# Gated linear attention and top-two routed experts added to the input

A Trainium2 kernel in raw Bass for eight cores, and a series of changes to it. Each change is traced through the code, then its result is given.

Each core takes one sequence of 2048 tokens by 1024 features, normalises it in 16 tiles, and keeps it transposed in `xnT` and as rows in `xn_d`. Key projections pass through an exponential with per-block maxima and are combined with values into `kv_sb`; queries read that, and the gated result goes to `zT`. A router picks two experts per token, and a table in `tab_d` lists the tokens of each of 56 expert tiles, which are gathered, multiplied by `we` and stored in `eo_d`; tiles 4 to 6 of an expert run only if its count reaches them. A last loop adds the input, the output projection and the two gathered expert rows. Python `Lane` objects record the steps of the five engines, and a token passed to a step makes its lane first wait for the semaphore count of a lane or a DMA, unless it has already waited for as much.

## The inputs

The reference program's inputs, by name, type and shape, before any split over the cores:

~~~text
L0_attn_x: float32 [8, 2048, 1024]
L0_attn_w_qkv: float32 [3072, 1024]
L0_attn_b_qkv: float32 [3072]
L0_attn_w_g1: float32 [64, 1024]
L0_attn_b_g1: float32 [64]
L0_attn_w_g2: float32 [1024, 64]
L0_attn_b_g2: float32 [1024]
L0_attn_w_out: float32 [1024, 1024]
L0_attn_b_out: float32 [1024]
L0_attn_ln_g: float32 [1024]
L0_attn_ln_b: float32 [1024]
L0_ffn_Wr: float32 [8, 1024]
L0_ffn_We: float32 [8, 1024, 1024]
~~~

## The kernel

This version passes the check below.

~~~python
import contextlib
import numpy as np
import concourse.bass as bass
import concourse.mybir as mybir
from concourse.bass_utils import run_bass_kernel_spmd
F32 = mybir.dt.float32
BF16 = mybir.dt.bfloat16
U32 = mybir.dt.uint32
I32 = mybir.dt.int32
AF = mybir.ActivationFunctionType
ALU = mybir.AluOpType
AX = mybir.AxisListType
T = 2048
D = 1024
HC = 8
NT = 16
NB = 4
E = 8
CAP = 769
ET = 7
SE = ET * 128
NSLOT = E * SE
NJE = E * ET
EPS = 1e-5
class Count:
    def __init__(self, sem):
        self.sem = sem
        self.n = 0
    def up(self, k):
        self.n += k
        return (self, self.n)
class Lane:
    def __init__(self, sem):
        self.count = Count(sem)
        self.steps = []
        self.passed = {}
    def after(self, *toks):
        for tok in toks:
            if tok is None:
                continue
            c, v = tok
            if self.passed.get(c, 0) < v:
                self.passed[c] = v
                self.steps.append((None, c, v))
    def run(self, make, *toks, sig=True):
        self.after(*toks)
        if not sig:
            self.steps.append((make, None, 0))
            return None
        self.steps.append((make, self.count, 1))
        return self.count.up(1)
    def move(self, slot, out, in_, *toks):
        self.after(*toks)
        self.steps.append((lambda eng: eng.dma_start(out=out, in_=in_), slot, 16))
        return slot.up(16)
    @contextlib.contextmanager
    def when(self, key, floor):
        outer, known, at = self.steps, dict(self.passed), {}
        self.steps = []
        yield
        for make, c, v in self.steps:
            if make is not None and c is not None:
                at[c] = at.get(c, 0) + v
        skip = [(c, c.n - k, k) for c, k in at.items()]
        outer.append((("when", key, floor, self.steps, skip), None, 0))
        self.steps = outer
        self.passed = known
    def play(self, eng, steps=None, vals=None):
        for make, c, v in (self.steps if steps is None else steps):
            if make is None:
                eng.wait_ge(c.sem, v)
            elif isinstance(make, tuple) and make[0] == "read":
                vals = [eng.value_load(make[1][0:1, k:k + 1]) for k in range(E)]
            elif isinstance(make, tuple):
                _, key, floor, body, skip = make
                with eng.If(vals[key] > floor):
                    self.play(eng, body, vals)
                with eng.Else():
                    for d, base, k in skip:
                        if base > 0:
                            eng.wait_ge(d.sem, base)
                        eng.sem_inc(d.sem, k)
            elif c is None:
                make(eng)
            else:
                make(eng).then_inc(c.sem, v)
def build_nc():
    nc = bass.Bass("TRN2", target_bir_lowering=False)
    def din(n, s):
        return nc.dram_tensor(n, s, F32, kind="ExternalInput").ap()
    x_tm = din("x_tm", [T, D])
    wq_t = din("wq_t", [D, D])
    wk_t = din("wk_t", [D, D])
    wv_t = din("wv_t", [D, D])
    wo_t = din("wo_t", [D, D])
    wg1_t = din("wg1_t", [D, 64])
    wg2_t = din("wg2_t", [64, D])
    wr_t = din("wr_t", [D, E])
    we = din("we", [E, D, D])
    bq_d = din("bq_d", [128, HC])
    bk_d = din("bk_d", [128, HC])
    bg1_d = din("bg1_d", [64, 1])
    bg2_d = din("bg2_d", [128, HC])
    bv_d = din("bv_d", [128, D])
    bo_d = din("bo_d", [128, D])
    gam_d = din("gam", [128, HC])
    bet_d = din("bet", [128, HC])
    ltri_d = din("ltri", [128, 128])
    ident_d = din("ident", [128, 128])
    y = nc.dram_tensor("y", [T, D], F32, kind="ExternalOutput").ap()
    xn_d = nc.dram_tensor("xn_d", [T, D], BF16, kind="Internal").ap()
    tab_d = nc.dram_tensor("tab_d", [NSLOT + 128, 1], U32, kind="Internal").ap()
    eo_d = nc.dram_tensor("eo_d", [NSLOT + 128, D], BF16, kind="Internal").ap()
    with contextlib.ExitStack() as ctx:
        def sb(n, s, d):
            return ctx.enter_context(nc.sbuf_tensor(n, s, d))
        def counter(n):
            return Count(ctx.enter_context(nc.semaphore(n)))
        xnt = sb("xnt", [128, NT * D], BF16)
        vq = sb("vq", [128, NT * D], BF16)
        stage = sb("stage", [128, NT * D], BF16)
        wring = [sb(f"wr{i}", [128, HC * D], BF16) for i in range(3)]
        wlate = sb("wlate", [128, 2 * HC * D], BF16)
        wsl = [w[:] for w in wring] + [wlate[:, 0:HC * D], wlate[:, HC * D:2 * HC * D]]
        wv3 = [w.rearrange("p (c o) -> p c o", c=HC) for w in wsl]
        xnT = xnt[:].rearrange("p (c t) -> p c t", c=HC)
        zT = xnT
        v_sb = vq[:].rearrange("p (n d) -> p n d", n=NT)
        qT = vq[:].rearrange("p (c t) -> p c t", c=HC)
        def cut(region, at, n, d=BF16):
            k = 2 if d == F32 else 1
            a = region[:, at // 2: at // 2 + n * k]
            return a.bitcast(d) if d != BF16 else a
        KB = 1024
        xf = [cut(wlate, (16 + i * 4) * KB, D, F32) for i in range(4)]
        xhi = [cut(stage, i * 2 * KB, D) for i in range(4)]
        lo = [cut(stage, (8 + i * 2) * KB, D) for i in range(2)]
        xloT = [cut(stage, (12 + i * 2) * KB, D).rearrange("p (c k) -> p c k", c=HC)
                for i in range(2)]
        xnf = [cut(stage, (16 + i * 4) * KB, D, F32) for i in range(2)]
        nil = cut(stage, 30 * KB, D)
        xg = [cut(stage, i * 2 * KB, D) for i in range(4)]
        xgT = [cut(stage, (8 + i * 2) * KB, D).rearrange("p (c k) -> p c k", c=HC)
               for i in range(3)]
        eo = [cut(stage, (14 + i * 2) * KB, D) for i in range(3)]
        n_sb = [cut(stage, (20 + i * 2) * KB, D) for i in range(4)]
        gate = [cut(stage, (28 + i) * KB, 512) for i in range(2)]
        t1 = [cut(stage, (30 + i) * KB, 512) for i in range(2)]
        xb = [cut(vq, i * 4 * KB, D, F32) for i in range(5)]
        g0 = [cut(vq, (20 + i * 2) * KB, D) for i in range(2)]
        g1 = [cut(vq, (24 + i * 2) * KB, D) for i in range(2)]
        bo_sb = cut(vq, 28 * KB, D, F32)
        bv_sb = sb("bv_sb", [128, D], F32)
        gh = sb("gh", [64, T], BF16)
        wg1_sb = sb("wg1_sb", [128, HC, 64], BF16)
        wg2_sb = sb("wg2_sb", [64, D], BF16)
        wr_f = sb("wr_f", [128, HC, E], F32)
        wr_hl = sb("wr_hl", [128, HC, 2 * E], BF16)
        ident = sb("ident_sb", [128, 128], BF16)
        ltri = sb("ltri_sb", [128, 128], BF16)
        ones = sb("ones", [128, 128], BF16)
        bq_sb = sb("bq_sb", [128, HC], F32)
        bk_sb = sb("bk_sb", [128, HC], F32)
        bg1_sb = sb("bg1_sb", [64, 1], F32)
        bg2_sb = sb("bg2_sb", [128, HC], F32)
        gam_sb = sb("gam_sb", [128, HC], F32)
        bet_sb = sb("bet_sb", [128, HC], F32)
        eps_sb = sb("eps_sb", [128, 1], F32)
        half_sb = sb("half_sb", [128, 1], F32)
        bst = sb("bst", [128, 2, 2, 6], F32)
        mv = sb("mv", [128, 2, 2], F32)
        sd = sb("sd", [128, 2], F32)
        rs = sb("rs", [128, 2], F32)
        nmr = sb("nmr", [128, 2], F32)
        eT = [sb(f"eT{i}", [128, 512], BF16) for i in range(3)]
        e_sb = [sb(f"e_sb{i}", [128, 512], BF16) for i in range(2)]
        kv_sb = sb("kv_sb", [128, HC, 128], BF16)
        kacc = sb("kacc", [128, 128], F32)
        nm = sb("nm", [128, 32], F32)
        nb = sb("nb", [128, 32], F32)
        zs = sb("zs", [128, 32], F32)
        mn = sb("mn", [128, HC], F32)
        sbs = sb("sbs", [128, 32], F32)
        zw = sb("zw", [128, 4], F32)
        zt = sb("zt", [128, 1], F32)
        rz = sb("rz", [128, 1], F32)
        sr = sb("sr", [128, 4], F32)
        lr2 = sb("lr2", [128, NT, 2 * E], F32)
        lg = sb("lg", [128, NT, E], F32)
        mx = sb("mx", [128, NT, 8], F32)
        mi = sb("mi", [128, NT, 8], U32)
        ef = sb("ef", [128, 2, NT], F32)
        io_i = sb("io_i", [128, E], I32)
        io_f = sb("io_f", [128, E], F32)
        oh = sb("oh", [128, 2, NT * E], F32)
        hb = sb("hb", [128, NT * E], BF16)
        dd = sb("dd", [128, NT], F32)
        ex = sb("ex", [128, NT], F32)
        wt = sb("wt", [128, 2, NT], F32)
        ctmp = sb("ctmp", [128, 2, NT * E], F32)
        cpos = sb("cpos", [128, NT * E], F32)
        pos = sb("pos", [128, 2, NT], F32)
        over = sb("over", [128, 2, NT], F32)
        slot_f = sb("slot_f", [128, 2, NT], F32)
        away = sb("away", [128, 2, NT], F32)
        slot = sb("slot", [128, 2 * NT], U32)
        pz_i = sb("pz_i", [128, 2], I32)
        pz_f = sb("pz_f", [128, 2], F32)
        tid = sb("tid", [128, NT], I32)
        pos_i = sb("pos_i", [128, 2 * NT], I32)
        prow = sb("prow", [128, 2 * NT], I32)
        pcol = sb("pcol", [128, 2 * NT], I32)
        trow_f = sb("trow_f", [128, 2, NT], F32)
        tcol_f = sb("tcol_f", [128, 2, NT], F32)
        trow = sb("trow", [128, 2 * NT], U32)
        tabs = sb("tabs", [128, NJE], U32)
        tz = sb("tz", [128, NJE + 1], U32)
        cnt_i = sb("cnt_i", [128, E], I32)
        with nc.psum_tensor("PS", [128, 4096], F32) as PS:
            bank = [PS[:, 512 * b: 512 * (b + 1)] for b in range(8)]
            bankh = [b.bitcast(BF16) for b in bank]
            btok = [None] * 8
            PE = Lane(ctx.enter_context(nc.semaphore("s_pe")))
            DV = Lane(ctx.enter_context(nc.semaphore("s_dv")))
            AC = Lane(ctx.enter_context(nc.semaphore("s_ac")))
            GP = Lane(ctx.enter_context(nc.semaphore("s_gp")))
            SP = Lane(ctx.enter_context(nc.semaphore("s_sp")))
            def mm(out, l, r, start, stop, *toks, sig=False):
                return PE.run(lambda e: e.matmul(out, l, r, start=start, stop=stop),
                              *toks, sig=sig)
            def tr(out, in_, *toks, sig=False):
                return PE.run(lambda e: e.transpose(out, in_, ident[:]), *toks, sig=sig)
            def act(out, in_, func, *toks, bias=0.0, scale=1.0, acc=None):
                if acc is None:
                    return AC.run(lambda e: e.activation(out, in_, func, bias=bias, scale=scale),
                                  *toks)
                return AC.run(lambda e: e.activation(out, in_, func, bias=bias, scale=scale,
                                                     accum_out=acc), *toks)
            def tcopy(lane, out, in_, *toks):
                if lane is AC:
                    return AC.run(lambda e: e.copy(out, in_), *toks)
                return lane.run(lambda e: e.tensor_copy(out, in_), *toks)
            def tt(lane, out, a, b, op, *toks):
                return lane.run(lambda e: e.tensor_tensor(out, a, b, op), *toks)
            def ts(lane, out, a, s1, op0, s2, op1, *toks):
                if op1 is None:
                    return lane.run(lambda e: e.tensor_scalar(out, a, s1, None, op0=op0), *toks)
                return lane.run(lambda e: e.tensor_scalar(out, a, s1, s2, op0=op0, op1=op1),
                                *toks)
            def stt(lane, out, a, s, b, op0, op1, *toks):
                return lane.run(lambda e: e.scalar_tensor_tensor(out, a, s, b, op0=op0, op1=op1),
                                *toks)
            def mset(lane, out, v, *toks):
                return lane.run(lambda e: e.memset(out, v), *toks)
            c_small = counter("c_small")
            c_smal2 = counter("c_smal2")
            c_x = [counter(f"c_x{i}") for i in range(4)]
            c_w = [counter(f"c_w{i}") for i in range(5)]
            c_wb = counter("c_wb")
            c_xd = [counter(f"c_xd{i}") for i in range(4)]
            def load_x(t, *toks):
                return SP.move(c_x[t % 4], xf[t % 4], x_tm[128 * t:128 * (t + 1), :], *toks)
            x_tok = {t: load_x(t) for t in range(4)}
            for dst, src in ((wr_f[:], wr_t.rearrange("(c p) e -> p c e", p=128)),
                             (bk_sb[:], bk_d), (bq_sb[:], bq_d), (bg1_sb[:], bg1_d),
                             (bg2_sb[:], bg2_d), (gam_sb[:], gam_d), (bet_sb[:], bet_d),
                             (bv_sb[:], bv_d)):
                t_small = AC.move(c_small, dst, src)
            mset(DV, eps_sb[:], EPS)
            mset(DV, half_sb[:], -0.5)
            mset(DV, ones[:], 1.0)
            t_const = mset(DV, kv_sb[:], 0.0)
            t_zero = AC.move(counter("c_zero"), eo_d[NSLOT:NSLOT + 128, :],
                             kv_sb[:].rearrange("p c k -> p (c k)"), t_const)
            GP.move(c_smal2, ident[:], ident_d)
            GP.move(c_smal2, ltri[:], ltri_d)
            tk = {}
            t_sm2 = GP.move(c_smal2, wr_hl[:, :, 0:E], wr_t.rearrange("(c p) e -> p c e", p=128))
            def w_half(slot, src, h, *toks):
                return GP.move(c_w[slot] if h == 0 else c_wb, wv3[slot][:, :, 512 * h:512 * (h + 1)],
                               src.rearrange("(c p) o -> p c o", p=128)[:, :, 512 * h:512 * (h + 1)],
                               *toks)
            def w_load(slot, src, *toks):
                return GP.move(c_w[slot], wv3[slot], src.rearrange("(c p) o -> p c o", p=128), *toks)
            t_wv = [w_half(0, wv_t, 0), w_half(0, wv_t, 1)]
            GP.run(lambda e: e.iota(io_i[:], [[1, E]], base=0, channel_multiplier=0))
            GP.run(lambda e: e.iota(pz_i[:], [[0, 2]], base=NSLOT, channel_multiplier=1))
            t_iota = GP.run(lambda e: e.iota(tid[:], [[128, NT]], base=0, channel_multiplier=1))
            t_tz = mset(GP, tz[:], 0)
            t_nil = mset(GP, nil, 0.0)
            tk["tab0"] = SP.move(counter("c_tz"), tab_d.rearrange("(p j) o -> p (j o)", p=128),
                                 tz[:], t_tz)
            t_wk = w_load(1, wk_t)
            c_wg = counter("c_wg")
            GP.move(c_wg, wg1_sb[:], wg1_t.rearrange("(c p) o -> p c o", p=128))
            t_wg = GP.move(c_wg, wg2_sb[:], wg2_t)
            t_wq = w_load(2, wq_t)
            t_wrlo = tt(DV, wr_hl[:, :, E:2 * E], wr_f[:], wr_hl[:, :, 0:E], ALU.subtract,
                        t_small, t_sm2)
            tcopy(DV, io_f[:], io_i[:], t_iota)
            t_iof = tcopy(DV, pz_f[:], pz_i[:])
            stat = {}
            xnf_tok = {}
            hi_tok = {}
            lo_tok = {}
            evh = {}
            evl = {}
            trl = {}
            trh = {}
            xd_tok = {}
            rt = {}
            v_tok = {}
            def h_stats(t):
                s = t % 2
                b0 = DV.run(lambda e: e.bn_stats(bst[:, s, 0, :], xf[t % 4][:, 0:512]),
                            x_tok[t], stat.get(t - 2))
                b1 = DV.run(lambda e: e.bn_stats(bst[:, s, 1, :], xf[t % 4][:, 512:1024]))
                m = DV.run(lambda e: e.bn_aggr(mv[:, s, :], bst[:, s, :, :].rearrange(
                    "p a b -> p (a b)")), b1)
                q = act(sd[:, s:s + 1], mv[:, s, 1:2], AF.Sqrt, m, t_const,
                        bias=eps_sb[:, 0:1])
                r = DV.run(lambda e: e.reciprocal(rs[:, s:s + 1], sd[:, s:s + 1]), q)
                n = ts(DV, nmr[:, s:s + 1], mv[:, s, 0:1], rs[:, s:s + 1], ALU.mult,
                       -1.0, ALU.mult, r)
                xnf_tok[t] = act(xnf[s], xf[t % 4], AF.Identity, n, lo_tok.get(t - 2),
                                 bias=nmr[:, s:s + 1], scale=rs[:, s:s + 1])
                stat[t] = xnf_tok[t]
                if t + 4 < NT:
                    x_tok[t + 4] = load_x(t + 4, xnf_tok[t])
            def h_hi(t):
                hi_tok[t] = tcopy(DV, xhi[t % 4], xnf[t % 2], xnf_tok[t], trh.get(t - 4),
                                  lo_tok.get(t - 4), xd_tok.get(t - 4))
                lo_tok[t] = tt(GP, lo[t % 2], xnf[t % 2], xhi[t % 4], ALU.subtract,
                               hi_tok[t], trl.get(t - 2))
                xd_tok[t] = SP.move(c_xd[t % 4], xn_d[128 * t:128 * (t + 1), :], xhi[t % 4],
                                    hi_tok[t])
            def h_trans(t, src, b, dst, tok, after):
                for c in range(HC):
                    p = tr(bankh[b][:, 128 * c:128 * (c + 1)], src[:, 128 * c:128 * (c + 1)],
                           tok, btok[b], t_sm2, sig=(c == HC - 1))
                btok[b] = tcopy(DV, dst, bankh[b].rearrange("p (c k) -> p c k", c=HC), p, after)
                return p, btok[b]
            def h_v(t):
                for h in range(2):
                    b = 3 + 2 * (t % 2) + h
                    for c in range(HC):
                        p = mm(bank[b], xnT[:, c, 128 * t:128 * (t + 1)],
                               wv3[0][:, c, 512 * h:512 * (h + 1)], c == 0, c == HC - 1,
                               t_wv[h], evh[t], btok[b], sig=(c == HC - 1))
                    v_tok[t] = btok[b] = tcopy(AC, v_sb[:, t, 512 * h:512 * (h + 1)], bank[b], p)
            def h_router(t):
                lgt = bank[7][:, 16 * t:16 * (t + 1)]
                for c in range(HC):
                    mm(lgt, xnT[:, c, 128 * t:128 * (t + 1)], wr_hl[:, c, :], c == 0, False,
                       t_wrlo)
                for c in range(HC):
                    rt[t] = mm(lgt[:, 0:E], xloT[t % 2][:, c, :], wr_hl[:, c, 0:E], False,
                               c == HC - 1, evl[t], sig=(c == HC - 1))
            h_stats(0)
            for s in range(NT + 1):
                if s + 1 < NT:
                    h_stats(s + 1)
                if s < NT:
                    h_hi(s)
                if s >= 1:
                    trl[s - 1], evl[s - 1] = h_trans(s - 1, lo[(s - 1) % 2], 2, xloT[(s - 1) % 2],
                                                     lo_tok[s - 1], rt.get(s - 3))
                    h_v(s - 1)
                if s < NT:
                    trh[s], evh[s] = h_trans(s, xhi[s % 4], s % 2, xnT[:, :, 128 * s:128 * (s + 1)],
                                        hi_tok[s], None)
                if s >= 1:
                    h_router(s - 1)
            t_xnT = evh[NT - 1]
            t_head_pe = rt[NT - 1]
            t_head_lo = evl[NT - 1]
            route = []
            def piece(f):
                route.append(f)
            def r_logits():
                a = tcopy(DV, lr2[:].rearrange("p n e -> p (n e)"), bank[7][:, 0:256], rt[NT - 1])
                btok[7] = a
                tk["lg"] = tt(DV, lg[:], lr2[:, :, 0:E], lr2[:, :, E:2 * E], ALU.add, a)
            piece(r_logits)
            def r_top(lo_t, hi_t):
                def f():
                    for t in range(lo_t, hi_t):
                        tk["mx"] = DV.run(lambda e, t=t: e.max(mx[:, t, :], lg[:, t, :]), tk["lg"])
                    for t in range(lo_t, hi_t):
                        tk["mi"] = DV.run(lambda e, t=t: e.max_index(mi[:, t, :], mx[:, t, :],
                                                                     lg[:, t, :]), tk["mx"])
                return f
            for q in range(4):
                piece(r_top(4 * q, 4 * q + 4))
            def r_onehot():
                for k in range(2):
                    a = tcopy(DV, ef[:, k, :], mi[:, :, k], tk["mi"])
                    tk["oh"] = tt(DV, oh[:, k, :].rearrange("p (n e) -> p n e", e=E),
                                  ef[:, k, :].rearrange("p (n o) -> p n o", o=1).broadcast_to(
                                      [128, NT, E]),
                                  io_f[:].rearrange("p (o e) -> p o e", o=1).broadcast_to(
                                      [128, NT, E]), ALU.is_equal, a, t_iof)
                tk["hb"] = tt(DV, hb[:], oh[:, 0, :], oh[:, 1, :], ALU.add, tk["oh"])
                tk["dd"] = tt(DV, dd[:], mx[:, :, 1], mx[:, :, 0], ALU.subtract)
            piece(r_onehot)
            def r_count():
                mm(bank[7][:, 0:128], ltri[:], hb[:], True, False, tk["hb"], btok[7], t_const)
                for s in range(1, NT):
                    p = mm(bank[7][:, 8 * s:128], ones[:], hb[:, 0:128 - 8 * s], False, s == NT - 1,
                           sig=(s == NT - 1))
                e = act(ex[:], dd[:], AF.Exp, tk["dd"])
                for s in range(NT):
                    q = mm(bank[7][:, 128:128 + E], ones[:], hb[:, 8 * s:8 * s + 8], s == 0,
                           s == NT - 1, sig=(s == NT - 1))
                tk["cp"] = tcopy(DV, cpos[:], bank[7][:, 0:128], p, q)
                btok[7] = tk["cnt"] = tcopy(DV, cnt_i[:], bank[7][:, 128:128 + E], q)
                a = ts(DV, wt[:, 0, :], ex[:], 1.0, ALU.add, None, None, e)
                a = DV.run(lambda e: e.reciprocal(wt[:, 0, :], wt[:, 0, :]), a)
                tk["wt"] = tt(DV, wt[:, 1, :], ex[:], wt[:, 0, :], ALU.mult, a)
            piece(r_count)
            def away_to(of, c, b):
                d = ts(DV, away[:], of[:], -1.0, ALU.mult, pz_f[:, 0:1], ALU.add, c, t_iof)
                d = tt(DV, away[:], away[:], over[:], ALU.mult, d, b)
                tk["aw"] = tt(DV, of[:], of[:], away[:], ALU.add, d)
                return of[:]
            def r_table():
                p3 = "p k n -> p (k n)"
                a = tcopy(DV, pos_i[:], pos[:].rearrange(p3), tk["pos"])
                b = DV.run(lambda e: e.tensor_single_scalar(pcol[:], pos_i[:], 7,
                                                            ALU.arith_shift_right), a)
                a = DV.run(lambda e: e.tensor_single_scalar(prow[:], pos_i[:], 127,
                                                            ALU.bitwise_and), a)
                a = tcopy(DV, trow_f[:].rearrange(p3), prow[:], a)
                b = tcopy(DV, tcol_f[:].rearrange(p3), pcol[:], b)
                b = stt(DV, tcol_f[:], ef[:], float(ET), tcol_f[:], ALU.mult, ALU.add, b)
                a = stt(DV, trow_f[:], trow_f[:], float(NJE), tcol_f[:], ALU.mult, ALU.add, a, b)
                tk["ti"] = tcopy(DV, trow[:], away_to(trow_f, a, tk["ov"]).rearrange(p3), tk["aw"])
            def r_slots():
                for k in range(2):
                    tk["ct"] = tt(DV, ctmp[:, k, :], oh[:, k, :], cpos[:], ALU.mult, tk["cp"])
                a = DV.run(lambda e: e.reduce_sum(
                    pos[:].rearrange("p k n -> p (k n)"),
                    ctmp[:].rearrange("p k (n e) -> p (k n) e", e=E), axis=AX.X), tk["ct"])
                tk["pos"] = a
                b = tk["ov"] = ts(DV, over[:], pos[:], float(CAP), ALU.is_ge, None, None, a)
                c = stt(DV, slot_f[:], ef[:], float(SE), pos[:], ALU.mult, ALU.add)
                tk["si"] = tcopy(DV, slot[:], away_to(slot_f, c, b).rearrange("p k n -> p (k n)"),
                                 tk["aw"])
            piece(r_slots)
            c_sc = counter("c_sc")
            def r_scatter():
                t_tab0 = tk["tab0"]
                for t in range(NT):
                    for k in range(2):
                        GP.after(tk["ti"], t_tab0)
                        col = k * NT + t
                        GP.steps.append((lambda e, t=t, col=col: e.indirect_dma_start(
                            out=tab_d, out_offset=bass.IndirectOffsetOnAxis(
                                ap=trow[:, col:col + 1], axis=0),
                            in_=tid[:, t:t + 1].bitcast(U32), in_offset=None), c_sc, 16))
                        tk["sc"] = c_sc.up(16)
                tk["tab"] = SP.move(counter("c_tab"), tabs[:],
                                    tab_d[0:NSLOT, :].rearrange("(p j) o -> p (j o)", p=128),
                                    tk["sc"])
            piece(r_table)
            piece(r_scatter)
            c_ez = counter("c_ez")
            for e in range(E):
                tk["ez"] = SP.move(
                    c_ez, eo_d[e * SE + 512:(e + 1) * SE, :].rearrange("(k p) d -> p k d", p=128),
                    nil.rearrange("p (o d) -> p o d", o=1).broadcast_to([128, ET - 4, D]),
                    t_nil, stat[NT - 1])
            t_v = v_tok[NT - 1]
            NJ = HC * NB
            nb_tok = {}
            ex_tok = {}
            et_tok = {}
            kv_pe = {}
            kf_tok = {}
            for b in range(8):
                pass
            def k_proj(j):
                ch, b = j // NB, j % NB
                bk = j % 3
                for c in range(HC):
                    p = mm(bank[bk], wv3[1][:, c, 128 * ch:128 * (ch + 1)],
                           xnT[:, c, 512 * b:512 * (b + 1)], c == 0, c == HC - 1,
                           t_wk, t_xnT, btok[bk], sig=(c == HC - 1))
                a = DV.run(lambda e: e.tensor_reduce(nm[:, j:j + 1], bank[bk], AX.X, ALU.max,
                                                     negate=True), p)
                nb_tok[j] = ts(DV, nb[:, j:j + 1], nm[:, j:j + 1], bk_sb[:, ch:ch + 1],
                               ALU.subtract, bk_sb[:, ch:ch + 1], ALU.add, a, t_small)
                ex_tok[j] = act(eT[j % 3][:], bank[bk], AF.Exp, nb_tok[j], kv_tr.get(j - 3),
                                bias=nb[:, j:j + 1], acc=zs[:, j:j + 1])
                btok[bk] = ex_tok[j]
            kv_tr = {}
            def k_trans(j):
                bk = 3 + j % 2
                for i in range(4):
                    p = tr(bankh[bk][:, 128 * i:128 * (i + 1)], eT[j % 3][:, 128 * i:128 * (i + 1)],
                           ex_tok[j], btok[bk], sig=(i == 3))
                kv_tr[j] = p
                et_tok[j] = btok[bk] = tcopy(DV, e_sb[j % 2][:], bankh[bk][:, 0:512], p,
                                             kv_pe.get(j - 2))
            def k_kv(j):
                ch, b = j // NB, j % NB
                bk = 5 + ch % 2
                for i in range(4):
                    p = mm(bank[bk][:, 128 * b:128 * (b + 1)], e_sb[j % 2][:, 128 * i:128 * (i + 1)],
                           v_sb[:, 4 * b + i, 128 * ch:128 * (ch + 1)], i == 0, i == 3,
                           et_tok[j], t_v, btok[bk] if b == 0 else None, sig=(i == 3))
                kv_pe[j] = p
                if b == NB - 1:
                    k_final(ch, bk, p)
            def k_final(ch, bk, p):
                q = slice(NB * ch, NB * ch + NB)
                a = DV.run(lambda e: e.tensor_reduce(mn[:, ch:ch + 1], nm[:, q], AX.X, ALU.min),
                           kf_tok.get(ch - 1))
                s = act(sbs[:, q], nm[:, q], AF.Exp, a, bias=mn[:, ch:ch + 1], scale=-1.0)
                a = tt(DV, zw[:], sbs[:, q], zs[:, q], ALU.mult, s)
                a = DV.run(lambda e: e.reduce_sum(zt[:], zw[:], axis=AX.X), a)
                a = DV.run(lambda e: e.reciprocal(rz[:], zt[:]), a)
                a = ts(DV, sr[:], sbs[:, q], rz[:, 0:1], ALU.mult, None, None, a)
                a = ts(DV, kacc[:], bank[bk][:, 0:128], sr[:, 0:1], ALU.mult, None, None, a, p)
                for b in range(1, NB):
                    a = stt(DV, kacc[:], bank[bk][:, 128 * b:128 * (b + 1)], sr[:, b:b + 1],
                            kacc[:], ALU.mult, ALU.add, a)
                btok[bk] = a
                for h in range(2):
                    r = slice(64 * h, 64 * h + 64)
                    kf_tok[ch] = tt(DV, kv_sb[r, ch, r], kacc[r, r],
                                    bv_sb[r, 128 * ch + 64 * h:128 * ch + 64 * h + 64], ALU.add,
                                    a, t_zero, t_small)
            for j in range(NJ + 3):
                if j < NJ:
                    k_proj(j)
                if 2 <= j < NJ + 2:
                    k_trans(j - 2)
                if j >= 3:
                    k_kv(j - 3)
                if route and j >= 1:
                    route.pop(0)()
            t_kv = kf_tok[HC - 1]
            q_tok = {}
            for j in range(NJ):
                oc, b = j // NB, j % NB
                bk = j % 4
                for c in range(HC):
                    p = mm(bank[bk], wv3[2][:, c, 128 * oc:128 * (oc + 1)],
                           xnT[:, c, 512 * b:512 * (b + 1)], c == 0, c == HC - 1,
                           t_wq, btok[bk], sig=(c == HC - 1))
                q_tok[j] = btok[bk] = act(qT[:, oc, 512 * b:512 * (b + 1)], bank[bk], AF.Silu, p,
                                          bias=bq_sb[:, oc:oc + 1])
            t_q = q_tok[NJ - 1]
            g_tok = {}
            for b in range(NB):
                bk = 4 + b % 2
                for c in range(HC):
                    p = mm(bank[bk][0:64, :], wg1_sb[:, c, :], xnT[:, c, 512 * b:512 * (b + 1)],
                           c == 0, c == HC - 1, t_wg, btok[bk], sig=(c == HC - 1))
                g_tok[b] = btok[bk] = ts(DV, gh[:, 512 * b:512 * (b + 1)], bank[bk][0:64, :],
                                         bg1_sb[:, 0:1], ALU.add, None, None, p, t_small)
            t_xn_free = p
            t_we = {}
            we_free = {}
            def load_we(e, slot, *toks):
                t_we[e] = w_load(slot, we[e:e + 1, :, :].rearrange("e a b -> (e a) b"), *toks)
            wslot = {}
            order = [3, 4, 0, 1, 2]
            for e in range(E):
                wslot[e] = order[e % 5]
            load_we(0, 3)
            load_we(1, 4, stat[NT - 1])
            load_we(2, 0, v_tok[NT - 1])
            load_we(3, 1, kv_pe[NJ - 1])
            load_we(4, 2, t_xn_free)
            DV.after(tk["ez"])
            SP.after(tk["ez"])
            n_tok = {}
            ntr = {}
            at_stat = {}
            z_tok = None
            gi = 0
            zsig = {}
            zmul = {}
            def a_out(t):
                b, i, s = t // 4, t % 4, t % 2
                for h in range(2):
                    bk = 2 * s + h
                    for c in range(4):
                        ch = 4 * h + c
                        p = mm(bank[bk][:, 128 * c:128 * (c + 1)], qT[:, ch, 128 * t:128 * (t + 1)],
                               kv_sb[:, ch, :], True, True, t_q, t_kv, btok[bk], sig=(c == 3))
                    m = DV.run(lambda e, h=h, bk=bk: e.bn_stats(bst[:, s, h, :], bank[bk]), p)
                m = DV.run(lambda e: e.bn_aggr(mv[:, s, :], bst[:, s, :, :].rearrange(
                    "p a b -> p (a b)")), m, at_stat.get(t - 2))
                a = ts(DV, sd[:, s:s + 1], mv[:, s, 1:2], EPS, ALU.add, None, None, m)
                r = tt(GP, rs[:, s:s + 1], sd[:, s:s + 1], half_sb[:], ALU.pow, a)
                n = ts(DV, nmr[:, s:s + 1], mv[:, s, 0:1], rs[:, s:s + 1], ALU.mult,
                       -1.0, ALU.mult, r)
                n_tok[t] = act(n_sb[i], PS[:, 1024 * s:1024 * (s + 1)], AF.Identity, n,
                               ntr.get(b - 1), lo_tok[NT - 1], t_head_pe, bias=nmr[:, s:s + 1], scale=rs[:, s:s + 1])
                at_stat[t] = n_tok[t]
                btok[2 * s] = btok[2 * s + 1] = n_tok[t]
                return p
            for b in range(NB):
                for i in range(4):
                    t_qfree = a_out(4 * b + i)
                for c in range(HC):
                    bk = 4 + gi % 2
                    g2 = gi % 2
                    p = mm(bank[bk], wg2_sb[0:64, 128 * c:128 * (c + 1)],
                           gh[:, 512 * b:512 * (b + 1)], True, True, g_tok[NB - 1], btok[bk],
                           sig=True)
                    zsig[gi] = btok[bk] = act(gate[g2], bank[bk], AF.Sigmoid, p, zmul.get(gi - 2),
                                              bias=bg2_sb[:, c:c + 1])
                    bk = 6 + gi % 2
                    for i in range(4):
                        p = tr(bankh[bk][:, 128 * i:128 * (i + 1)], n_sb[i][:, 128 * c:128 * (c + 1)],
                               n_tok[4 * b + i], btok[bk], sig=(i == 3))
                    ntr[b] = p
                    btok[bk] = ts(DV, t1[g2], bankh[bk][:, 0:512], gam_sb[:, c:c + 1], ALU.mult,
                                  bet_sb[:, c:c + 1], ALU.add, p, zmul.get(gi - 2))
                    zmul[gi] = tt(DV, zT[:, c, 512 * b:512 * (b + 1)], t1[g2], gate[g2], ALU.mult,
                                  btok[bk], zsig[gi], t_xn_free)
                    gi += 1
            t_z = zmul[gi - 1]
            c_xg = [counter(f"c_xg{i}") for i in range(4)]
            c_eo = [counter(f"c_eo{i}") for i in range(3)]
            xg_tok = {}
            xtr = {}
            xgt_tok = {}
            mo_pe = {}
            eo_tok = {}
            st_tok = {}
            def row0(j):
                return (j // ET) * SE + (j % ET) * 128
            lanes = (PE, DV, AC, SP)
            for lane in lanes:
                lane.after(tk["cnt"])
                lane.steps.append((("read", cnt_i), None, 0))
            SURE = 4
            @contextlib.contextmanager
            def tile(j, *on):
                with contextlib.ExitStack() as st:
                    if j % ET >= SURE:
                        for lane in on:
                            st.enter_context(lane.when(j // ET, 128 * (j % ET)))
                    yield
            def m_load(j):
                m_load_now(j)
            def m_trans(j):
                with tile(j, PE, AC):
                    m_trans_now(j)
            def m_out(j):
                with tile(j, PE, DV, AC, SP):
                    p = m_out_now(j)
                e = j // ET
                if j % ET == ET - 1:
                    if e + 5 < E:
                        load_we(e + 5, wslot[e], p)
                    elif e + 5 == E:
                        tk["wo_slot"] = wslot[e]
                        tk["wo"] = w_load(wslot[e], wo_t, p)
            def m_load_now(j):
                GP.after(tk["tab"], xg_tok.get(j - 4), xtr.get(j - 4), *[xd_tok[t] for t in range(NT - 4, NT)])
                GP.steps.append((lambda e: e.indirect_dma_start(
                    out=xg[j % 4], out_offset=None, in_=xn_d,
                    in_offset=bass.IndirectOffsetOnAxis(ap=tabs[:, j:j + 1], axis=0)),
                    c_xg[j % 4], 16))
                xg_tok[j] = c_xg[j % 4].up(16)
            def m_trans_now(j):
                bk = j % 2
                for c in range(HC):
                    p = tr(bankh[bk][:, 128 * c:128 * (c + 1)], xg[j % 4][:, 128 * c:128 * (c + 1)],
                           xg_tok[j], btok[bk], sig=(c == HC - 1))
                xtr[j] = p
                xgt_tok[j] = btok[bk] = tcopy(AC, xgT[j % 3],
                                              bankh[bk].rearrange("p (c k) -> p c k", c=HC), p,
                                              mo_pe.get(j - 3))
            def m_out_now(j):
                e = j // ET
                for h in range(2):
                    bk = 2 + 2 * (j % 3) + h
                    for c in range(HC):
                        p = mm(bank[bk], xgT[j % 3][:, c, :],
                               wv3[wslot[e]][:, c, 512 * h:512 * (h + 1)], c == 0, c == HC - 1,
                               t_we[e], xgt_tok[j], btok[bk], sig=(c == HC - 1))
                    lane = DV if h == 0 else AC
                    eo_tok[(j, h)] = btok[bk] = tcopy(lane, eo[j % 3][:, 512 * h:512 * (h + 1)],
                                                      bank[bk], p, st_tok.get(j - 3))
                mo_pe[j] = p
                st_tok[j] = SP.move(c_eo[j % 3], eo_d[row0(j):row0(j) + 128, :], eo[j % 3],
                                    eo_tok[(j, 0)], eo_tok[(j, 1)])
                return p
            for j in range(4):
                m_load(j)
            m_trans(0)
            for j in range(NJE):
                if j + 1 < NJE:
                    m_trans(j + 1)
                if j + 4 < NJE:
                    m_load(j + 4)
                m_out(j)
            t_st = [st_tok[NJE - 1], st_tok[NJE - 2], st_tok[NJE - 3]]
            c_xb = [counter(f"c_xb{i}") for i in range(5)]
            c_g0 = [counter(f"c_g0{i}") for i in range(2)]
            c_g1 = [counter(f"c_g1{i}") for i in range(2)]
            c_y = [counter(f"c_y{i}") for i in range(5)]
            t_bo = SP.move(counter("c_bo"), bo_sb, bo_d, t_qfree)
            xb_tok = {}
            xo_tok = {}
            ga = {}
            gb = {}
            r1 = {}
            y_tok = {}
            fin = {}
            def gather(done, dst, col, *toks):
                GP.after(*toks)
                GP.steps.append((lambda e: e.indirect_dma_start(
                    out=dst, out_offset=None, in_=eo_d,
                    in_offset=bass.IndirectOffsetOnAxis(ap=slot[:, col:col + 1], axis=0)),
                    done, 16))
                return done.up(16)
            def o_fetch(t):
                xb_tok[t] = SP.move(c_xb[t % 5], xb[t % 5], x_tm[128 * t:128 * (t + 1), :],
                                    t_qfree, y_tok.get(t - 5))
                ga[t] = gather(c_g0[t % 2], g0[t % 2], t, t_qfree, tk["si"], t_zero, *t_st,
                               r1.get((t - 2, 0)))
                gb[t] = gather(c_g1[t % 2], g1[t % 2], NT + t, r1.get((t - 2, 1)))
                xo_tok[t] = tt(GP, xb[t % 5], xb[t % 5], bo_sb, ALU.add, xb_tok[t], t_bo)
            def o_sum(t):
                a = stt(DV, xb[t % 5], g0[t % 2], wt[:, 0, t:t + 1], xb[t % 5], ALU.mult, ALU.add,
                        ga[t], xo_tok[t], tk["wt"])
                r1[(t, 0)] = a
                r1[(t, 1)] = stt(DV, xb[t % 5], g1[t % 2], wt[:, 1, t:t + 1], xb[t % 5], ALU.mult,
                                 ALU.add, gb[t], a)
            o_fetch(0)
            o_fetch(1)
            for t in range(NT):
                o_sum(t)
                if t + 2 < NT:
                    o_fetch(t + 2)
                s = t % 4
                for h in range(2):
                    bk = 2 * s + h
                    for c in range(HC):
                        p = mm(bank[bk], zT[:, c, 128 * t:128 * (t + 1)],
                               wv3[tk["wo_slot"]][:, c, 512 * h:512 * (h + 1)], c == 0, c == HC - 1,
                               tk["wo"], t_z, btok[bk], sig=(c == HC - 1))
                a = tt(DV, xb[t % 5], PS[:, 1024 * s:1024 * (s + 1)], xb[t % 5], ALU.add,
                       p, r1[(t, 1)])
                btok[2 * s] = btok[2 * s + 1] = a
                y_tok[t] = AC.move(c_y[t % 5], y[128 * t:128 * (t + 1), :], xb[t % 5], a)
            for t in range(NT - 5, NT):
                AC.after(y_tok[t])
            with nc.Block() as block:
                @block.tensor
                def _(eng):
                    PE.play(eng)
                @block.vector
                def _(eng):
                    DV.play(eng)
                @block.scalar
                def _(eng):
                    AC.play(eng)
                @block.sync
                def _(eng):
                    SP.play(eng)
                @block.gpsimd
                def _(eng):
                    GP.play(eng)
    return nc
_NC_CACHE = None
def kernel(L0_attn_x, L0_attn_w_qkv, L0_attn_b_qkv, L0_attn_w_g1, L0_attn_b_g1,
           L0_attn_w_g2, L0_attn_b_g2, L0_attn_w_out, L0_attn_b_out, L0_attn_ln_g,
           L0_attn_ln_b, L0_ffn_Wr, L0_ffn_We):
    global _NC_CACHE
    def f(a):
        return np.asarray(a, np.float32)
    def tr(a):
        return np.ascontiguousarray(f(a).T)
    def cols(a):
        return np.ascontiguousarray(f(a).reshape(HC, 128).T)
    def rows(a):
        return np.ascontiguousarray(np.broadcast_to(f(a)[None, :], (128, D)))
    x = f(L0_attn_x)
    w_qkv = f(L0_attn_w_qkv)
    b_qkv = f(L0_attn_b_qkv)
    shared = {
        "wq_t": tr(w_qkv[0:D]),
        "wk_t": tr(w_qkv[D:2 * D]),
        "wv_t": tr(w_qkv[2 * D:3 * D]),
        "wg1_t": tr(L0_attn_w_g1),
        "wg2_t": tr(L0_attn_w_g2),
        "wo_t": tr(L0_attn_w_out),
        "wr_t": tr(L0_ffn_Wr),
        "we": np.ascontiguousarray(f(L0_ffn_We)),
        "bq_d": cols(b_qkv[0:D]),
        "bk_d": cols(b_qkv[D:2 * D]),
        "bv_d": rows(b_qkv[2 * D:3 * D]),
        "bg1_d": np.ascontiguousarray(f(L0_attn_b_g1)[:, None]),
        "bg2_d": cols(L0_attn_b_g2),
        "bo_d": rows(L0_attn_b_out),
        "gam": cols(L0_attn_ln_g),
        "bet": cols(L0_attn_ln_b),
        "ltri": np.triu(np.ones((128, 128), np.float32), 1),
        "ident": np.eye(128, dtype=np.float32),
    }
    in_maps = []
    for b in range(8):
        m = dict(shared)
        m["x_tm"] = np.ascontiguousarray(x[b])
        in_maps.append(m)
    if _NC_CACHE is None:
        _NC_CACHE = build_nc()
    res = run_bass_kernel_spmd(_NC_CACHE, in_maps, core_ids=list(range(8)))
    return np.stack([np.asarray(r["y"], np.float32) for r in res.results], axis=0)
~~~

## The check

Each version is built for the chip and then run in the instruction-level simulator with its race detector on. The run must end, and the outputs must be finite and agree with the reference within bounds. A version can fail by a data race (a PSUM bank conflict among them), a semaphore race, a deadlock, NaN or inf, wrong values, a read of memory that it has not written, or a refusal by the build. The simulator fills memory that was never written with NaN and refuses most reads of bytes that still belong to an earlier tile.

## Change 1, to the kernel above

~~~diff
--- before.py
+++ after.py
@@ -138,7 +138,6 @@
         xloT = [cut(stage, (12 + i * 2) * KB, D).rearrange("p (c k) -> p c k", c=HC)
                 for i in range(2)]
         xnf = [cut(stage, (16 + i * 4) * KB, D, F32) for i in range(2)]
-        nil = cut(stage, 30 * KB, D)
         xg = [cut(stage, i * 2 * KB, D) for i in range(4)]
         xgT = [cut(stage, (8 + i * 2) * KB, D).rearrange("p (c k) -> p c k", c=HC)
                for i in range(3)]
@@ -215,7 +214,6 @@
         trow = sb("trow", [128, 2 * NT], U32)
         tabs = sb("tabs", [128, NJE], U32)
         tz = sb("tz", [128, NJE + 1], U32)
-        cnt_i = sb("cnt_i", [128, E], I32)
         with nc.psum_tensor("PS", [128, 4096], F32) as PS:
             bank = [PS[:, 512 * b: 512 * (b + 1)] for b in range(8)]
             bankh = [b.bitcast(BF16) for b in bank]
@@ -287,7 +285,6 @@
             GP.run(lambda e: e.iota(pz_i[:], [[0, 2]], base=NSLOT, channel_multiplier=1))
             t_iota = GP.run(lambda e: e.iota(tid[:], [[128, NT]], base=0, channel_multiplier=1))
             t_tz = mset(GP, tz[:], 0)
-            t_nil = mset(GP, nil, 0.0)
             tk["tab0"] = SP.move(counter("c_tz"), tab_d.rearrange("(p j) o -> p (j o)", p=128),
                                  tz[:], t_tz)
             t_wk = w_load(1, wk_t)
@@ -409,11 +406,7 @@
                     p = mm(bank[7][:, 8 * s:128], ones[:], hb[:, 0:128 - 8 * s], False, s == NT - 1,
                            sig=(s == NT - 1))
                 e = act(ex[:], dd[:], AF.Exp, tk["dd"])
-                for s in range(NT):
-                    q = mm(bank[7][:, 128:128 + E], ones[:], hb[:, 8 * s:8 * s + 8], s == 0,
-                           s == NT - 1, sig=(s == NT - 1))
-                tk["cp"] = tcopy(DV, cpos[:], bank[7][:, 0:128], p, q)
-                btok[7] = tk["cnt"] = tcopy(DV, cnt_i[:], bank[7][:, 128:128 + E], q)
+                btok[7] = tk["cp"] = tcopy(DV, cpos[:], bank[7][:, 0:128], p)
                 a = ts(DV, wt[:, 0, :], ex[:], 1.0, ALU.add, None, None, e)
                 a = DV.run(lambda e: e.reciprocal(wt[:, 0, :], wt[:, 0, :]), a)
                 tk["wt"] = tt(DV, wt[:, 1, :], ex[:], wt[:, 0, :], ALU.mult, a)
@@ -464,12 +457,6 @@
                                     tk["sc"])
             piece(r_table)
             piece(r_scatter)
-            c_ez = counter("c_ez")
-            for e in range(E):
-                tk["ez"] = SP.move(
-                    c_ez, eo_d[e * SE + 512:(e + 1) * SE, :].rearrange("(k p) d -> p k d", p=128),
-                    nil.rearrange("p (o d) -> p o d", o=1).broadcast_to([128, ET - 4, D]),
-                    t_nil, stat[NT - 1])
             t_v = v_tok[NT - 1]
             NJ = HC * NB
             nb_tok = {}
@@ -574,8 +561,6 @@
             load_we(2, 0, v_tok[NT - 1])
             load_we(3, 1, kv_pe[NJ - 1])
             load_we(4, 2, t_xn_free)
-            DV.after(tk["ez"])
-            SP.after(tk["ez"])
             n_tok = {}
             ntr = {}
             at_stat = {}
@@ -635,41 +620,14 @@
             st_tok = {}
             def row0(j):
                 return (j // ET) * SE + (j % ET) * 128
-            lanes = (PE, DV, AC, SP)
-            for lane in lanes:
-                lane.after(tk["cnt"])
-                lane.steps.append((("read", cnt_i), None, 0))
-            SURE = 4
-            @contextlib.contextmanager
-            def tile(j, *on):
-                with contextlib.ExitStack() as st:
-                    if j % ET >= SURE:
-                        for lane in on:
-                            st.enter_context(lane.when(j // ET, 128 * (j % ET)))
-                    yield
             def m_load(j):
-                m_load_now(j)
-            def m_trans(j):
-                with tile(j, PE, AC):
-                    m_trans_now(j)
-            def m_out(j):
-                with tile(j, PE, DV, AC, SP):
-                    p = m_out_now(j)
-                e = j // ET
-                if j % ET == ET - 1:
-                    if e + 5 < E:
-                        load_we(e + 5, wslot[e], p)
-                    elif e + 5 == E:
-                        tk["wo_slot"] = wslot[e]
-                        tk["wo"] = w_load(wslot[e], wo_t, p)
-            def m_load_now(j):
-                GP.after(tk["tab"], xg_tok.get(j - 4), xtr.get(j - 4), *[xd_tok[t] for t in range(NT - 4, NT)])
+                GP.after(tk["tab"], xtr.get(j - 4), *[xd_tok[t] for t in range(NT - 4, NT)])
                 GP.steps.append((lambda e: e.indirect_dma_start(
                     out=xg[j % 4], out_offset=None, in_=xn_d,
                     in_offset=bass.IndirectOffsetOnAxis(ap=tabs[:, j:j + 1], axis=0)),
                     c_xg[j % 4], 16))
                 xg_tok[j] = c_xg[j % 4].up(16)
-            def m_trans_now(j):
+            def m_trans(j):
                 bk = j % 2
                 for c in range(HC):
                     p = tr(bankh[bk][:, 128 * c:128 * (c + 1)], xg[j % 4][:, 128 * c:128 * (c + 1)],
@@ -678,7 +636,7 @@
                 xgt_tok[j] = btok[bk] = tcopy(AC, xgT[j % 3],
                                               bankh[bk].rearrange("p (c k) -> p c k", c=HC), p,
                                               mo_pe.get(j - 3))
-            def m_out_now(j):
+            def m_out(j):
                 e = j // ET
                 for h in range(2):
                     bk = 2 + 2 * (j % 3) + h
@@ -692,7 +650,12 @@
                 mo_pe[j] = p
                 st_tok[j] = SP.move(c_eo[j % 3], eo_d[row0(j):row0(j) + 128, :], eo[j % 3],
                                     eo_tok[(j, 0)], eo_tok[(j, 1)])
-                return p
+                if j % ET == ET - 1:
+                    if e + 5 < E:
+                        load_we(e + 5, wslot[e], p)
+                    elif e + 5 == E:
+                        tk["wo_slot"] = wslot[e]
+                        tk["wo"] = w_load(wslot[e], wo_t, p)
             for j in range(4):
                 m_load(j)
             m_trans(0)
~~~

The change runs every expert tile unconditionally, removing the counts, the branches and the zero fill of `eo_d` from `nil`, and drops `xg_tok.get(j - 4)` from the waits in `m_load`. Two things are to be checked: whether `xtr.get(j - 4)` alone orders each gather after the previous one into `xg[j % 4]`, and whether every `eo_d` row the final gathers read is written by a store that `t_st` covers.

`m_trans(j)` makes `PE` wait on `xg_tok[j]`, the full count of gather j on `c_xg[j % 4]`, before eight transposes read `xg[j % 4]`; the last of them signals `xtr[j]`. No branch surrounds them now, so the wait precedes the increment in all 56 tiles. The Trainium skill's TensorE page states that matmuls complete in program order. When `GP` sees `xtr.get(j - 4)`, gather j - 4 has landed whole and been read, so the next gather into that slot is ordered.

`t_st` holds the last store on each of the three `c_eo` semaphores. The 56 tiles put 19, 19 and 18 stores on them, and the awaited 304, 304 and 288 are the whole sums, so every store has landed. They cover 56 × 128 = 7168 rows, which is `NSLOT`. A kept position is below `CAP`, 769, hence in tiles 0 to 6 of its expert. `away_to` sends the rest to the rows from `NSLOT` on, zeroed under `t_zero`. `ga` waits on both, and `gb` follows it on the `GP` lane.

Verdict: it passes the check.

Result: the version passed the check.

## Change 2, to the kernel above

~~~diff
--- before.py
+++ after.py
@@ -138,7 +138,6 @@
         xloT = [cut(stage, (12 + i * 2) * KB, D).rearrange("p (c k) -> p c k", c=HC)
                 for i in range(2)]
         xnf = [cut(stage, (16 + i * 4) * KB, D, F32) for i in range(2)]
-        nil = cut(stage, 30 * KB, D)
         xg = [cut(stage, i * 2 * KB, D) for i in range(4)]
         xgT = [cut(stage, (8 + i * 2) * KB, D).rearrange("p (c k) -> p c k", c=HC)
                for i in range(3)]
@@ -287,7 +286,6 @@
             GP.run(lambda e: e.iota(pz_i[:], [[0, 2]], base=NSLOT, channel_multiplier=1))
             t_iota = GP.run(lambda e: e.iota(tid[:], [[128, NT]], base=0, channel_multiplier=1))
             t_tz = mset(GP, tz[:], 0)
-            t_nil = mset(GP, nil, 0.0)
             tk["tab0"] = SP.move(counter("c_tz"), tab_d.rearrange("(p j) o -> p (j o)", p=128),
                                  tz[:], t_tz)
             t_wk = w_load(1, wk_t)
@@ -464,12 +462,6 @@
                                     tk["sc"])
             piece(r_table)
             piece(r_scatter)
-            c_ez = counter("c_ez")
-            for e in range(E):
-                tk["ez"] = SP.move(
-                    c_ez, eo_d[e * SE + 512:(e + 1) * SE, :].rearrange("(k p) d -> p k d", p=128),
-                    nil.rearrange("p (o d) -> p o d", o=1).broadcast_to([128, ET - 4, D]),
-                    t_nil, stat[NT - 1])
             t_v = v_tok[NT - 1]
             NJ = HC * NB
             nb_tok = {}
@@ -574,8 +566,6 @@
             load_we(2, 0, v_tok[NT - 1])
             load_we(3, 1, kv_pe[NJ - 1])
             load_we(4, 2, t_xn_free)
-            DV.after(tk["ez"])
-            SP.after(tk["ez"])
             n_tok = {}
             ntr = {}
             at_stat = {}
@@ -663,7 +653,7 @@
                         tk["wo_slot"] = wslot[e]
                         tk["wo"] = w_load(wslot[e], wo_t, p)
             def m_load_now(j):
-                GP.after(tk["tab"], xg_tok.get(j - 4), xtr.get(j - 4), *[xd_tok[t] for t in range(NT - 4, NT)])
+                GP.after(tk["tab"], xtr.get(j - 4), *[xd_tok[t] for t in range(NT - 4, NT)])
                 GP.steps.append((lambda e: e.indirect_dma_start(
                     out=xg[j % 4], out_offset=None, in_=xn_d,
                     in_offset=bass.IndirectOffsetOnAxis(ap=tabs[:, j:j + 1], axis=0)),
~~~

The change removes `nil` and the zero fill of `eo_d`, keeps the branches that skip tiles, and drops `xg_tok.get(j - 4)` from the waits in `m_load_now`. Two things are to be checked: whether `xtr.get(j - 4)` implies on both branches that the earlier gather into `xg[j % 4]` has landed, and whether the final gathers read only `eo_d` rows that a tile has stored.

`tile(j, PE, AC)` wraps `m_trans_now(j)` in `when` for tiles 4 to 6 of an expert, while `m_load` gathers every tile. On the taken branch `PE` waits on `xg_tok[j]` before the transposes that yield `xtr[j]`. Under `eng.Else()` it waits only for its own semaphore to reach `base`, then runs `eng.sem_inc(d.sem, k)`. `s_pe` then reaches `xtr[j]` with no wait on `c_xg[j % 4]`.

The eight counts sum to 4096, so at most five exceed 768 and at least three experts skip their last tile. For any skipped tile, whether 4, 5 or 6, of an expert but the last, the gather four tiles on writes the same `xg` slot of `stage` behind that `s_pe` value alone. The Trainium skill's DMA page says a later descriptor on a queue may finish its write first. The two writes race, and the older rows can end on top.

A kept position is an exclusive prefix count, so it lies below its expert's count and its tile runs and stores. The `eo_d` rows are sound; the gathers are not.

Verdict: it fails with a data race.

Result: the version failed with a data race.

~~~text
RaceCondition: Single-core race (core 0)
WRITE(stage) without proper synchronization with prior op WRITE(stage) that updates c_xg0 to 32, but this WRITE only waited on c_xg0 >= 16. Both are SDMA packets (numbered per (queue, engine) ring, over the whole run, in the order their producers registered them): prior is packets on SWDGE queue 0 (qPoolDynamic) engines 0,1,2,3,4,5,6,7,8,9,10,11,12,13,14,15 (#50 on engine 0); current is packets on SWDGE queue 0 (qPoolDynamic) engines 0,1,2,3,4,5,6,7,8,9,10,11,12,13,14,15 (#54 on engine 0): same ring (engine 0), but no packet from #50 up to (not including) #54 carries DMB or WB, and a bit on th [cut]
[cut]
~~~

## Change 3, to the kernel above

~~~diff
--- before.py
+++ after.py
@@ -574,8 +574,6 @@
             load_we(2, 0, v_tok[NT - 1])
             load_we(3, 1, kv_pe[NJ - 1])
             load_we(4, 2, t_xn_free)
-            DV.after(tk["ez"])
-            SP.after(tk["ez"])
             n_tok = {}
             ntr = {}
             at_stat = {}
~~~

The change removes the waits of the `DV` and `SP` lanes on `tk["ez"]`, the last of the zero fills of `eo_d` from `nil`. Two things are to be checked: whether the fills have finished reading `nil` before `DV` writes `t1` over the same bytes of `stage`, and whether the fills have landed in `eo_d` before the stores in `m_out_now` and the final gathers touch those rows.

`nil` is the 2 KB of `stage` at 30 KB, and `t1[0]` and `t1[1]` are the 1 KB views at 30 KB and 31 KB. Eight `SP` DMAs read `nil` and each adds 16 to `c_ez`, so only 128 shows that the last read is over. `DV` writes `t1[g2]` behind `p`, from transposes of `n_sb`, and `zmul.get(gi - 2)`, its own count. The deleted lines were the only waits on `tk["ez"]`, and nothing in that chain touches `c_ez`. The first `t1` write is therefore unordered against a fill still reading those bytes, which could copy activations into `eo_d` in place of zeros.

The second place is still ordered. The fills cover rows 512 to 895 of each expert, and `m_out_now` stores tiles 4 to 6 there behind `eo_tok` alone. The `t1` write has no such cover, because the gating loop precedes the first expert gather and every expert store. It races with the read of `stage`.

Verdict: it fails with a data race.

Result: the version failed with a data race.

~~~text
RaceCondition: Single-core race (core 0)
WRITE(stage) without proper synchronization with prior op READ(stage) that updates c_ez to 128, but this WRITE only waited on c_ez >= 0. The prior op is SDMA packets on HWDGE queue of SP (qSPDynamicHW) engines 0,1,2,3,4,5,6,7,8,9,10,11,12,13,14,15 (#40 on engine 0).
Prior Instruction I-6981 :  SP DMACopy out=[dt.bfloat16@eo_d_set+6946816:[[1024, 128], [131072, 3], [1, 1024]]] in=[dt.bfloat16@stage_set+15360:[[16384, 128], [0, 3], [1, 1024]]] queue=qSPDynamicHW mode=Copy oob_is_err=True cce_op=AluOpType.bypass single_packet=False ant_dge_precooked=True  update:S[c_ez]+=16
[cut]
~~~
